# Constant loading and setup moved from the third phase into the first, a split first load in the contraction phase, and a new order of products in the output bank

A Trainium2 kernel in raw Bass, reviewed for correctness before it was run.

## The reference

~~~python
import numpy as np
import jax
import jax.numpy as jnp
def _softmax(x, axis=-1):
    return jax.nn.softmax(x, axis=axis)
def _gelu(x):
    return jax.nn.gelu(x, approximate=True)
def _silu(x):
    return jax.nn.silu(x)
def _sigmoid(x):
    return jax.nn.sigmoid(x)
def _layernorm(x, axis=-1, eps=1e-5):
    m = jnp.mean(x, axis=axis, keepdims=True)
    v = jnp.var(x, axis=axis, keepdims=True)
    return (x - m) / jnp.sqrt(v + eps)
def _scatter_add(tgt, idx, src, axis=0):
    return tgt.at[idx].add(src)
def _segment_sum(src, seg, n):
    return jax.ops.segment_sum(src, seg, n)
kernel_name = 'mk_conv_seq_d1_conv_nhwc128_f384e9'
def setup_inputs(seed: int = 0):
    np.random.seed(seed)
    _w = jnp.asarray
    def _rec_inputs():
        import jax
        import jax.numpy as jnp
        _gk = jax.random.key(seed)
        x = -0.000125 + 0.9999 * jax.random.normal(jax.random.fold_in(_gk, 1), (1, 512, 512, 128), jnp.float32)
        return x
    x = _rec_inputs()
    def _L0_conv_setup():
        import jax, jax.numpy as jnp
        import numpy as np
        B, N, D = (1, 512, 128)
        LN_EPS = 1e-05
        key = jax.random.key(seed)
        ks = jax.random.split(key, 9)
        s = 1.0 / np.sqrt(D)
        return {'pair_rep': jax.random.normal(ks[0], (B, N, N, D), dtype=jnp.float32), 'Wa': jax.random.normal(ks[1], (D, D), dtype=jnp.float32) * s, 'ba': jnp.zeros((D,), dtype=jnp.float32), 'Wb': jax.random.normal(ks[2], (D, D), dtype=jnp.float32) * s, 'bb': jnp.zeros((D,), dtype=jnp.float32), 'Wg': jax.random.normal(ks[3], (D, D), dtype=jnp.float32) * s, 'bg': jnp.zeros((D,), dtype=jnp.float32), 'Wo': jax.random.normal(ks[4], (D, D), dtype=jnp.float32) * s, 'bo': jnp.zeros((D,), dtype=jnp.float32), 'gamma': jnp.ones((D,), dtype=jnp.float32), 'beta': jnp.zeros((D,), dtype=jnp.float32)}
    _L0_conv_all = _L0_conv_setup()
    _L0_conv_in = {k: v for k, v in _L0_conv_all.items() if k in ('Wa', 'ba', 'Wb', 'bb', 'Wg', 'bg', 'Wo', 'bo', 'gamma', 'beta', )}
    del _L0_conv_all
    return {
        "x": x,
        "L0_conv_Wa": _L0_conv_in["Wa"],
        "L0_conv_ba": _L0_conv_in["ba"],
        "L0_conv_Wb": _L0_conv_in["Wb"],
        "L0_conv_bb": _L0_conv_in["bb"],
        "L0_conv_Wg": _L0_conv_in["Wg"],
        "L0_conv_bg": _L0_conv_in["bg"],
        "L0_conv_Wo": _L0_conv_in["Wo"],
        "L0_conv_bo": _L0_conv_in["bo"],
        "L0_conv_gamma": _L0_conv_in["gamma"],
        "L0_conv_beta": _L0_conv_in["beta"],
    }
def reference(x, L0_conv_Wa, L0_conv_ba, L0_conv_Wb, L0_conv_bb, L0_conv_Wg, L0_conv_bg, L0_conv_Wo, L0_conv_bo, L0_conv_gamma, L0_conv_beta):
    import jax
    import jax.numpy as jnp
    def _L0_conv_ref(pair_rep, Wa, ba, Wb, bb, Wg, bg, Wo, bo, gamma, beta):
        import jax, jax.numpy as jnp
        import numpy as np
        B, N, D = (1, 512, 128)
        LN_EPS = 1e-05
        a = pair_rep @ Wa + ba
        b = pair_rep @ Wb + bb
        g = jax.nn.sigmoid(pair_rep @ Wg + bg)
        update = jnp.einsum('bjic,bjkc->bikc', a, b)
        update = g * update
        update = update @ Wo + bo
        x = pair_rep + update
        mu = jnp.mean(x, axis=-1, keepdims=True)
        var = jnp.mean(jnp.square(x - mu), axis=-1, keepdims=True)
        return (x - mu) * jax.lax.rsqrt(var + LN_EPS) * gamma + beta
    def _gn(v, G=32, eps=1e-5):
        B_, H_, W_, C_ = v.shape
        g = v.reshape(B_, H_, W_, G, C_ // G)
        m = jnp.mean(g, axis=(1, 2, 4), keepdims=True)
        s = jnp.var(g, axis=(1, 2, 4), keepdims=True)
        return ((g - m) / jnp.sqrt(s + eps)).reshape(v.shape)
    def _ln_c(v, eps=1e-6):
        m = jnp.mean(v, axis=-1, keepdims=True)
        s = jnp.var(v, axis=-1, keepdims=True)
        return (v - m) / jnp.sqrt(s + eps)
    def _ln_t(v, eps=1e-5):
        m = jnp.mean(v, axis=-1, keepdims=True)
        s = jnp.var(v, axis=-1, keepdims=True)
        return (v - m) / jnp.sqrt(s + eps)
    def _to_tokens(v):
        B_, H_, W_, C_ = v.shape
        return v.reshape(B_, H_ * W_, C_)
    def _from_tokens(t, like):
        return t.reshape(like.shape)
    x = _L0_conv_ref(x, L0_conv_Wa, L0_conv_ba, L0_conv_Wb, L0_conv_bb, L0_conv_Wg, L0_conv_bg, L0_conv_Wo, L0_conv_bo, L0_conv_gamma, L0_conv_beta)
    return x
_drawn_inputs = setup_inputs
def setup_inputs(seed=0):
    import zlib
    import numpy as np
    out = dict(_drawn_inputs(seed))
    spreads = {'L0_conv_ba': (0.0, 0.1),
     'L0_conv_bb': (0.0, 0.1),
     'L0_conv_bg': (0.0, 0.1),
     'L0_conv_bo': (0.0, 0.8),
     'L0_conv_gamma': (1.0, 0.2),
     'L0_conv_beta': (0.0, 0.1)}
    factors = {}
    for name, (base, spread) in spreads.items():
        noise = np.random.default_rng([zlib.crc32(name.encode()), seed]).standard_normal(out[name].shape)
        drawn = base * np.exp(spread * noise) if base else spread * noise
        out[name] = jnp.asarray(drawn.astype(out[name].dtype))
    for name, factor in factors.items():
        out[name] = (out[name] * factor).astype(out[name].dtype)
    return out
~~~

## The kernel before

This version passed the check below.

~~~python
from contextlib import ExitStack
import numpy as np
import concourse.bass as bass
from concourse import mybir
from concourse.alu_op_type import AluOpType as ALU
F32 = mybir.dt.float32
F32R = mybir.dt.float32r
I32 = mybir.dt.int32
BF16 = mybir.dt.bfloat16
ACT = mybir.ActivationFunctionType
P = 128
N = 512
ROW_TILES = N // P
COL_BLOCK = 64
COL_BLOCKS = N // COL_BLOCK
UNITS = COL_BLOCKS * ROW_TILES
CHUNK_COLS = 16
QUARTERS = COL_BLOCK // CHUNK_COLS
CHUNK = CHUNK_COLS * P
CHUNKS = N * N // CHUNK
GROUP = 4
GROUPS = P // GROUP
RUN = GROUP * COL_BLOCK
PAD = 1024
EPS = 1e-5
def project(nc, xT, Wa, Wb, ba, bb, ab_scratch):
    PSUM_SLOTS = 4
    GCOLS = 4
    STEPS = COL_BLOCK // GCOLS
    QSTEPS = STEPS // QUARTERS
    with ExitStack() as ctx:
        sb = lambda name, shape, dt=F32: ctx.enter_context(nc.sbuf_tensor(name, shape, dt))
        sem = lambda name: ctx.enter_context(nc.semaphore(name))
        w_ab = sb("w_ab", [P, 2 * P])
        bias_ab = sb("bias_ab", [P, 2 * P])
        x_tile = sb("x_tile", [P, QUARTERS, CHUNK_COLS, P])
        stage = sb("stage", [P, 2, 2 * P, COL_BLOCK])
        ps = ctx.enter_context(nc.psum_tensor("ps_ab", [P, PSUM_SLOTS, GCOLS, 2 * P], F32))
        weights_in = sem("p1_weights_in")
        bias_in = sem("p1_bias_in")
        x_in = [sem(f"p1_x_in{q}") for q in range(QUARTERS)]
        products = sem("p1_products")
        staged = sem("p1_staged")
        stored = [sem(f"p1_stored{s}") for s in range(2)]
        block = ctx.enter_context(nc.Block())
        @block.sync
        def _(sp):
            sp.dma_start(w_ab[:, 0:P], Wa).then_inc(weights_in, 16)
            sp.dma_start(w_ab[:, P:2 * P], Wb).then_inc(weights_in, 16)
            sp.dma_start(bias_ab[:, 0:P], ba[None, :].to_broadcast([P, P])).then_inc(bias_in, 16)
            sp.dma_start(bias_ab[:, P:2 * P], bb[None, :].to_broadcast([P, P])).then_inc(bias_in, 16)
            def store(cb, jt, unit):
                sp.wait_ge(staged, STEPS * (unit + 1))
                for ab in range(2):
                    sp.dma_start(
                        ab_scratch[:, ab, cb, jt, :, :].rearrange("g p f -> p g f"),
                        stage[:, jt % 2, ab * P:(ab + 1) * P, :].rearrange("p (g c) i -> p g (c i)", c=GROUP),
                    ).then_inc(stored[jt % 2], 16)
            def unit_step(cb, jt, first):
                unit = cb * ROW_TILES + jt
                for q in range(QUARTERS):
                    if not first:
                        sp.wait_ge(products, STEPS * (unit - 1) + QSTEPS * (q + 1))
                    sp.dma_start(x_tile[:, q, :, :].rearrange("p a b -> p (a b)"),
                                 xT[cb * QUARTERS + (jt * (N // CHUNK_COLS) + q), :, :]).then_inc(x_in[q], 16)
                if not first:
                    if jt:
                        store(cb, jt - 1, unit - 1)
                    else:
                        store(cb - 1, ROW_TILES - 1, unit - 1)
            for jt in range(ROW_TILES):
                unit_step(0, jt, jt == 0)
            with sp.Fori(1, COL_BLOCKS) as cb:
                for jt in range(ROW_TILES):
                    unit_step(cb, jt, False)
            store(COL_BLOCKS - 1, ROW_TILES - 1, UNITS - 1)
            for s in range(2):
                sp.wait_ge(stored[s], 16 * UNITS)
        @block.tensor
        def _(pe):
            pe.wait_ge(weights_in, 32)
            def unit_step(unit, primed):
                for q in range(QUARTERS):
                    pe.wait_ge(x_in[q], 16 * (unit + 1))
                    for g in range(QSTEPS):
                        step = unit * STEPS + (q * QSTEPS + g)
                        if primed or q:
                            pe.wait_ge(staged, step - (PSUM_SLOTS - 1))
                        for i in range(GCOLS):
                            last = nc.tensor.matmul(ps[:, g, i, :], x_tile[:, q, g * GCOLS + i, :], w_ab[:, :],
                                                    start=i % 2 == 0, stop=True, skip_group_check=True)
                        last.then_inc(products, 1)
            for jt in range(ROW_TILES):
                unit_step(jt, jt > 0)
            with pe.Fori(1, COL_BLOCKS) as cb:
                for jt in range(ROW_TILES):
                    unit_step(cb * ROW_TILES + jt, True)
        @block.vector
        def _(dve):
            dve.wait_ge(bias_in, 32)
            def unit_step(unit, jt, primed):
                if primed:
                    dve.wait_ge(stored[jt % 2], 16 * (unit - jt % 2))
                for s in range(STEPS):
                    dve.wait_ge(products, unit * STEPS + (s + 1))
                    nc.vector.tensor_tensor(
                        stage[:, jt % 2, :, s * GCOLS:(s + 1) * GCOLS],
                        ps[:, s % PSUM_SLOTS, :, :].rearrange("p i c -> p c i"),
                        bias_ab[:, :].unsqueeze(2).to_broadcast([P, 2 * P, GCOLS]), ALU.add).then_inc(staged, 1)
            for jt in range(ROW_TILES):
                unit_step(jt, jt, jt >= 2)
            with dve.Fori(1, COL_BLOCKS) as cb:
                for jt in range(ROW_TILES):
                    unit_step(cb * ROW_TILES + jt, jt, True)
def contract(nc, ab_scratch, u_scratch):
    with ExitStack() as ctx:
        sb = lambda name, shape, dt=F32: ctx.enter_context(nc.sbuf_tensor(name, shape, dt))
        sem = lambda name: ctx.enter_context(nc.semaphore(name))
        group_ab = sb("group_ab", [P, 2, 2, COL_BLOCKS, ROW_TILES, GROUP, COL_BLOCK], F32R)
        high = sb("ab_high", [P, 2, 2, ROW_TILES, N], F32R)
        b_lows = sb("b_low", [P, 2, ROW_TILES, N], F32R)
        u_out = sb("u_out", [P, 2, ROW_TILES, N])
        ps = ctx.enter_context(nc.psum_tensor("ps_u", [P, 2, ROW_TILES, N], F32))
        loaded = [sem(f"p2_loaded{s}") for s in range(2)]
        highs = sem("p2_highs")
        lows = sem("p2_lows")
        products = sem("p2_products")
        evacuated = sem("p2_evacuated")
        stored = [sem(f"p2_stored{s}") for s in range(2)]
        block = ctx.enter_context(nc.Block())
        def raw(slot, ab, c):
            return group_ab[:, slot, ab, :, :, c, :]
        def by_block(rows):
            return rows.rearrange("p t (b i) -> p b t i", i=COL_BLOCK)
        @block.sync
        def _(sp):
            def load(group, slot):
                for ab in range(2):
                    sp.dma_start(
                        group_ab[:, slot, ab].rearrange("p b t c i -> p (b t) (c i)").bitcast(F32),
                        ab_scratch[group, ab].rearrange("b t p f -> p (b t) f")).then_inc(loaded[slot], 16)
            def store(group, c):
                channel = group * GROUP + c
                sp.wait_ge(evacuated, channel + 1)
                for kt in range(ROW_TILES):
                    sp.dma_start(
                        u_scratch[channel, :, kt * P:(kt + 1) * P, :].rearrange("t k r -> k t r"),
                        u_out[:, c % 2, kt, :].rearrange("p (t r) -> p t r", r=P)).then_inc(stored[c % 2], 16)
            def group_step(group, slot, more):
                for c in range(GROUP):
                    store(group, c)
                if more:
                    sp.wait_ge(products, GROUP * (group + 1))
                    load(group + 2, slot)
            load(0, 0)
            load(1, 1)
            with sp.Fori(0, GROUPS // 2 - 1) as it:
                for slot in range(2):
                    group_step(it * 2 + slot, slot, True)
            for slot in range(2):
                group_step(GROUPS - 2 + slot, slot, False)
            for s in range(2):
                sp.wait_ge(stored[s], 16 * ROW_TILES * P // 2)
        @block.scalar
        def _(act):
            def cut_high(group, slot, c, primed):
                if c == 0:
                    act.wait_ge(loaded[slot], 16 * group + (32 - 16 * slot))
                if primed:
                    act.wait_ge(products, group * GROUP + (c - 1))
                for ab in range(2):
                    nc.scalar.activation(by_block(high[:, c % 2, ab]), raw(slot, ab, c).bitcast(F32),
                                         ACT.Copy).then_inc(highs, 1)
            def evacuate(group, c, primed):
                act.wait_ge(products, group * GROUP + (c + 1))
                if primed:
                    act.wait_ge(stored[c % 2], 16 * ROW_TILES // 2 * (group * GROUP + c - c % 2))
                nc.scalar.activation(u_out[:, c % 2, :, :], ps[:, c % 2, :, :], ACT.Copy).then_inc(evacuated, 1)
            def group_step(group, slot, first, last):
                for c in range(GROUP):
                    evacuate(group, c, not (first and c < 2))
                    if c < 2:
                        cut_high(group, slot, c + 2, True)
                    elif not last:
                        cut_high(group + 1, 1 - slot, c - 2, True)
            cut_high(0, 0, 0, False)
            cut_high(0, 0, 1, False)
            for slot in range(2):
                group_step(slot, slot, slot == 0, False)
            with act.Fori(1, GROUPS // 2 - 1) as it:
                for slot in range(2):
                    group_step(it * 2 + slot, slot, False, False)
            for slot in range(2):
                group_step(GROUPS - 2 + slot, slot, False, slot == 1)
        @block.vector
        def _(dve):
            with dve.Fori(0, GROUPS // 2) as it:
                for slot in range(2):
                    for c in range(GROUP):
                        channel = it * (2 * GROUP) + (slot * GROUP + c)
                        for ab in range(2):
                            dve.wait_ge(highs, channel * 2 + (ab + 1))
                            low = by_block(b_lows[:, c % 2]) if ab else raw(slot, 0, c)
                            nc.vector.tensor_tensor(low, raw(slot, ab, c).bitcast(F32),
                                                    by_block(high[:, c % 2, ab]).bitcast(F32), ALU.subtract).then_inc(lows, 1)
        @block.tensor
        def _(pe):
            def channel_step(group, slot, c, primed):
                channel = group * GROUP + c
                pe.wait_ge(lows, channel * 2 + 2)
                if primed:
                    pe.wait_ge(evacuated, channel - 1)
                for kt in range(ROW_TILES):
                    columns = slice(kt * P, (kt + 1) * P)
                    for jt in range(ROW_TILES):
                        a_high = high[:, c % 2, 0, jt, :]
                        a_low = group_ab[:, slot, 0, :, jt, c, :]
                        b_high = high[:, c % 2, 1, jt, columns]
                        b_low = b_lows[:, c % 2, jt, columns]
                        acc = ps[:, c % 2, kt, :]
                        nc.tensor.matmul(acc, b_high, a_high, start=jt == 0, stop=False)
                        nc.tensor.matmul(acc, b_high, a_low, start=False, stop=False)
                        last = nc.tensor.matmul(acc, b_low, a_high, start=False, stop=jt == ROW_TILES - 1)
                last.then_inc(products, 1)
            for slot in range(2):
                for c in range(GROUP):
                    channel_step(slot, slot, c, slot > 0 or c >= 2)
            with pe.Fori(1, GROUPS // 2) as it:
                for slot in range(2):
                    for c in range(GROUP):
                        channel_step(it * 2 + slot, slot, c, True)
def finish(nc, xT, Wg, Wo, bg, bo, gamma, beta, u_scratch, out):
    RING = 3
    TILES = 4
    SUBS = CHUNK_COLS // TILES
    STEPS = CHUNKS * SUBS
    BODY = RING * SUBS
    LOOPS = STEPS // BODY
    BANKS = 6
    AHEAD = 2
    BETA_SPLIT = 3
    BATCH = 3
    BATCH_TILES = BATCH * TILES
    BATCHES = BODY // BATCH
    ROOT_ROUNDS = 3
    ROOT_SEED = float(0x5F3759DF)
    CHAIN = 8 + 3 * ROOT_ROUNDS - 1
    NORM_LAG, GAMMA_LAG, BETA_LAG = 5, 6, 7
    with ExitStack() as ctx:
        sb = lambda name, shape, dt=F32: ctx.enter_context(nc.sbuf_tensor(name, shape, dt))
        sem = lambda name: ctx.enter_context(nc.semaphore(name))
        w_g = sb("w_g", [P, P])
        w_o = sb("w_o", [P, P])
        ident = sb("ident", [P, P])
        bias_g = sb("bias_g", [P, 1])
        gamma_b = sb("gamma_b", [P, P])
        beta_b = sb("beta_b", [P, P])
        bo_rest = sb("bo_rest", [3, N])
        bo_part = sb("bo_part", [3, 3, N], BF16)
        bo_split = sb("bo_split", [3, N], BF16)
        bo_sum = sb("bo_sum", [3, N])
        ones3 = sb("ones3", [3, P], BF16)
        x_t = sb("x_t", [P, RING, SUBS, N])
        u_t = sb("u_t", [P, RING, SUBS, N])
        o_t = sb("o_t", [P, RING, CHUNK_COLS, P])
        gated = sb("gated", [P, SUBS, N])
        stats = sb("stats", [P, BATCHES, BATCH_TILES, 6])
        sums = sb("sums", [P, BATCHES, BATCH_TILES, 2])
        diff = sb("diff", [P, BATCHES, BATCH_TILES])
        sqdiff = sb("sqdiff", [P, BATCHES, BATCH_TILES])
        var_part = sb("var_part", [P, BATCHES, BATCH_TILES])
        var = sb("var", [P, BATCHES, BATCH_TILES])
        scale = sb("scale", [P, BATCHES, ROOT_ROUNDS + 1, BATCH_TILES])
        root = sb("root", [P, BATCHES, ROOT_ROUNDS, BATCH_TILES])
        residual = sb("residual", [P, BATCHES, ROOT_ROUNDS, BATCH_TILES])
        shift = sb("shift", [P, BATCHES, BATCH_TILES])
        ps_g = ctx.enter_context(nc.psum_tensor("ps_g", [P, 2, N], F32))
        ps_o = ctx.enter_context(nc.psum_tensor("ps_o", [P, BANKS, TILES, P], F32))
        consts_in = sem("p3_consts_in")
        setup = sem("p3_setup")
        bo_chain = sem("p3_bo_chain")
        consts_ready = sem("p3_consts_ready")
        x_in = [sem(f"p3_x_in{s}") for s in range(RING)]
        u_in = [sem(f"p3_u_in{s}") for s in range(RING)]
        gate_sums = sem("p3_gate_sums")
        gates = sem("p3_gates")
        gateds = sem("p3_gateds")
        outputs = sem("p3_outputs")
        chain = sem("p3_chain")
        shifts = sem("p3_shifts")
        normed = sem("p3_normed")
        scaled = sem("p3_scaled")
        finished_pool = sem("p3_finished_pool")
        finished_dve = sem("p3_finished_dve")
        stored = [sem(f"p3_stored{s}") for s in range(RING)]
        block = ctx.enter_context(nc.Block())
        def moved(lap, k, by):
            return lap + (k + by) // BODY, (k + by) % BODY
        def at_least(lap, k, bound):
            return not isinstance(lap, int) or lap * BODY + k >= bound
        def exists(lap, k, ahead):
            return not isinstance(lap, int) or lap * BODY + k + ahead < STEPS
        def run_steps(engine, body):
            for k in range(BODY):
                body(0, k)
            with engine.Fori(1, LOOPS) as lap:
                for k in range(BODY):
                    body(lap, k)
            for k in range(STEPS - LOOPS * BODY):
                body(LOOPS, k)
        def o_step(k):
            return o_t[:, k // SUBS, k % SUBS * TILES:(k % SUBS + 1) * TILES, :]
        @block.sync
        def _(sp):
            sp.dma_start(w_g[:, :], Wg).then_inc(consts_in, 16)
            sp.dma_start(w_o[:, :], Wo).then_inc(consts_in, 16)
            sp.dma_start(bias_g[:, :], bg[:, None]).then_inc(consts_in, 16)
            sp.dma_start(gamma_b[:, :], gamma[None, :].to_broadcast([P, P])).then_inc(consts_in, 16)
            sp.dma_start(beta_b[:, :], beta[None, :].to_broadcast([P, P])).then_inc(consts_in, 16)
            for t in range(TILES):
                sp.dma_start(bo_rest[:, t * P:(t + 1) * P], bo[None, :].to_broadcast([3, P])).then_inc(consts_in, 16)
            def load(chunk, slot):
                sp.dma_start(x_t[:, slot].rearrange("p a b -> p (a b)"), xT[chunk]).then_inc(x_in[slot], 16)
                sp.dma_start(u_t[:, slot].rearrange("p a b -> p (a b)"),
                             u_scratch[:, chunk, :]).then_inc(u_in[slot], 16)
            def store(chunk, slot):
                sp.wait_ge(finished_pool, SUBS * (chunk + 1))
                sp.wait_ge(finished_dve, SUBS * (chunk + 1))
                sp.dma_start(out[chunk], o_t[:, slot].rearrange("p a b -> p (a b)")).then_inc(stored[slot], 16)
            def reload(chunk, slot):
                sp.wait_ge(outputs, SUBS * (chunk + 1))
                load(chunk + RING, slot)
            for chunk in range(RING):
                load(chunk, chunk)
            reload(0, 0)
            reload(1, 1)
            with sp.Fori(0, (CHUNKS - 5) // RING) as lap:
                for slot in range(RING):
                    store(lap * RING + slot, slot)
                    reload(lap * RING + (slot + 2), (slot + 2) % RING)
            for chunk in range(CHUNKS - 5, CHUNKS):
                store(chunk, chunk % RING)
            for slot in range(RING):
                sp.wait_ge(stored[slot], 16 * len(range(slot, CHUNKS, RING)))
        @block.tensor
        def _(pe):
            pe.wait_ge(consts_in, 16 * (5 + TILES))
            pe.wait_ge(consts_ready, 2)
            def gate_product(lap, k):
                step = lap * BODY + k
                if k % SUBS == 0:
                    pe.wait_ge(x_in[k // SUBS], lap * 16 + 16)
                if at_least(lap, k, 2):
                    pe.wait_ge(gateds, step - 1)
                nc.tensor.matmul(ps_g[:, k % 2, :], w_g[:, :], x_t[:, k // SUBS, k % SUBS, :],
                                 start=True, stop=True).then_inc(gate_sums, 1)
            def output(lap, k):
                step = lap * BODY + k
                bank = k % BANKS
                if at_least(lap, k, BANKS):
                    pe.wait_ge(normed, step - (BANKS - 1))
                pe.wait_ge(gateds, step + 1)
                nc.tensor.matmul(ps_o[:, bank].rearrange("p t c -> p (t c)"), ones3[:, :], bo_split[:, :],
                                 start=True, stop=False, skip_group_check=True)
                for t in range(TILES):
                    acc = ps_o[:, bank, t, :]
                    rows = slice(t * P, (t + 1) * P)
                    nc.tensor.matmul(acc, x_t[:, k // SUBS, k % SUBS, rows], ident[:, :], is_transpose=True,
                                     start=False, stop=False, skip_group_check=True)
                    last = nc.tensor.matmul(acc, gated[:, k % SUBS, rows], w_o[:, :],
                                            start=False, stop=True, skip_group_check=True)
                last.then_inc(outputs, 1)
            def body(lap, k):
                output(lap, k)
                if exists(lap, k, AHEAD):
                    gate_product(*moved(lap, k, AHEAD))
            for k in range(AHEAD):
                gate_product(0, k)
            run_steps(pe, body)
        @block.scalar
        def _(act):
            act.wait_ge(consts_in, 16 * (5 + TILES))
            def sigmoid(lap, k):
                step = lap * BODY + k
                act.wait_ge(gate_sums, step + 1)
                nc.scalar.activation(ps_g[:, k % 2, :], ps_g[:, k % 2, :], ACT.Sigmoid,
                                     bias=bias_g[:, 0:1]).then_inc(gates, 1)
            def normalise(lap, k):
                batch = k // BATCH
                if k % BATCH == 0:
                    act.wait_ge(shifts, lap * BATCHES + (batch + 1))
                if k % SUBS == 0 and at_least(lap, k, BODY):
                    act.wait_ge(stored[k // SUBS], lap * 16)
                for t in range(TILES):
                    i = k % BATCH * TILES + t
                    last = nc.scalar.activation(o_step(k)[:, t, :], ps_o[:, k % BANKS, t, :], ACT.Identity,
                                                scale=scale[:, batch, ROOT_ROUNDS, i:i + 1],
                                                bias=shift[:, batch, i:i + 1])
                last.then_inc(normed, 1)
            def body(lap, k):
                if at_least(lap, k, NORM_LAG):
                    normalise(*moved(lap, k, -NORM_LAG))
                if exists(lap, k, AHEAD):
                    sigmoid(*moved(lap, k, AHEAD))
            for k in range(AHEAD):
                sigmoid(0, k)
            run_steps(act, body)
            for step in range(STEPS - NORM_LAG, STEPS):
                normalise(*moved(0, step, 0))
        @block.vector
        def _(dve):
            dve.wait_ge(consts_in, 16 * (5 + TILES))
            dve.wait_ge(consts_ready, 1)
            for i in range(3):
                nc.vector.tensor_copy(bo_part[:, i, :], bo_rest[:, :]).then_inc(bo_chain, 1)
                dve.wait_ge(bo_chain, 3 * i + 1)
                nc.vector.tensor_tensor(bo_rest[:, :], bo_rest[:, :], bo_part[:, i, :],
                                        ALU.subtract).then_inc(bo_chain, 1)
                if i == 0:
                    nc.vector.tensor_scalar(bo_sum[:, :], bo_part[:, 0, :], ident[0:3, 0:1], None,
                                            ALU.mult).then_inc(bo_chain, 1)
                else:
                    nc.vector.scalar_tensor_tensor(bo_sum[:, :], bo_part[:, i, :], ident[0:3, i:i + 1], bo_sum[:, :],
                                                   ALU.mult, ALU.add).then_inc(bo_chain, 1)
                dve.wait_ge(bo_chain, 3 * i + 3)
            nc.vector.tensor_copy(bo_split[:, :], bo_sum[:, :]).then_inc(consts_ready, 1)
            def gating(lap, k):
                step = lap * BODY + k
                slot, sub = k // SUBS, k % SUBS
                if sub == 0:
                    dve.wait_ge(u_in[slot], lap * 16 + 16)
                dve.wait_ge(gates, step + 1)
                if at_least(lap, k, SUBS):
                    dve.wait_ge(outputs, step - (SUBS - 1))
                nc.vector.tensor_tensor(gated[:, sub, :], ps_g[:, k % 2, :], u_t[:, slot, sub, :],
                                        ALU.mult).then_inc(gateds, 1)
            def statistics(lap, k, t):
                if t == 0:
                    dve.wait_ge(outputs, lap * BODY + (k + 1))
                return nc.vector.bn_stats(stats[:, k // BATCH, k % BATCH * TILES + t, :], ps_o[:, k % BANKS, t, :])
            def on_chain(lap, batch, count):
                dve.wait_ge(chain, lap * (CHAIN * BATCHES) + (CHAIN * batch + count))
            def differences(lap, b):
                on_chain(lap, b, 1)
                nc.vector.tensor_tensor(diff[:, b], stats[:, b, :, 1], stats[:, b, :, 4],
                                        ALU.subtract).then_inc(chain, 1)
                nc.vector.tensor_tensor(sums[:, b], stats[:, b, :, 1:3], stats[:, b, :, 4:6],
                                        ALU.add).then_inc(chain, 1)
            def squares(lap, b):
                on_chain(lap, b, 3)
                nc.vector.tensor_tensor(sqdiff[:, b], diff[:, b], diff[:, b], ALU.mult).then_inc(chain, 1)
                nc.vector.tensor_scalar(var_part[:, b], sums[:, b, :, 1], 4.0 / P, 4 * EPS,
                                        ALU.mult, ALU.add).then_inc(chain, 1)
            def variance(lap, b):
                on_chain(lap, b, 5)
                nc.vector.tensor_tensor(var[:, b], var_part[:, b], sqdiff[:, b], ALU.add).then_inc(chain, 1)
            def root_seed(lap, b):
                on_chain(lap, b, 6)
                nc.vector.tensor_scalar(scale[:, b, 0, :].bitcast(I32), var[:, b].bitcast(I32), -0.5, ROOT_SEED,
                                        ALU.mult, ALU.add).then_inc(chain, 1)
            def root_start(lap, b):
                on_chain(lap, b, 7)
                nc.vector.tensor_tensor(root[:, b, 0, :], var[:, b], scale[:, b, 0, :], ALU.mult).then_inc(chain, 1)
            def root_residual(lap, b, n):
                on_chain(lap, b, 8 + 3 * n)
                nc.vector.scalar_tensor_tensor(residual[:, b, n, :], root[:, b, n, :], -0.5, scale[:, b, n, :],
                                               ALU.mult, ALU.mult).then_inc(chain, 1)
            def root_update(lap, b, n):
                on_chain(lap, b, 9 + 3 * n)
                nc.vector.scalar_tensor_tensor(scale[:, b, n + 1, :], residual[:, b, n, :], 1.5, scale[:, b, n, :],
                                               ALU.add, ALU.mult).then_inc(chain, 1)
                if n + 1 < ROOT_ROUNDS:
                    nc.vector.scalar_tensor_tensor(root[:, b, n + 1, :], residual[:, b, n, :], 1.5, root[:, b, n, :],
                                                   ALU.add, ALU.mult).then_inc(chain, 1)
            def mean_shift(lap, b):
                on_chain(lap, b, CHAIN)
                nc.vector.scalar_tensor_tensor(shift[:, b], sums[:, b, :, 0], -0.5, scale[:, b, ROOT_ROUNDS, :],
                                               ALU.mult, ALU.mult).then_inc(shifts, 1)
            def add_beta(lap, k):
                dve.wait_ge(scaled, lap * BODY + (k + 1))
                tiles = o_step(k)[:, BETA_SPLIT:TILES, :]
                nc.vector.tensor_tensor(tiles, tiles,
                                        beta_b[:, :].unsqueeze(1).to_broadcast([P, TILES - BETA_SPLIT, P]),
                                        ALU.add).then_inc(finished_dve, 1)
            def gating_ahead(lap, k):
                if exists(lap, k, AHEAD):
                    gating(*moved(lap, k, AHEAD))
            def beta_behind(lap, k):
                if at_least(lap, k, BETA_LAG):
                    add_beta(*moved(lap, k, -BETA_LAG))
            def body(lap, k):
                old_lap, old_k = moved(lap, k, -BATCH)
                old = old_k // BATCH
                small = at_least(lap, k, BATCH)
                if k % BATCH == 0:
                    statistics(lap, k, 0)
                    if small:
                        root_start(old_lap, old)
                    statistics(lap, k, 1)
                    if small:
                        root_residual(old_lap, old, 0)
                    statistics(lap, k, 2)
                    if small:
                        root_update(old_lap, old, 0)
                    statistics(lap, k, 3)
                    if small:
                        root_residual(old_lap, old, 1)
                    gating_ahead(lap, k)
                    if small:
                        root_update(old_lap, old, 1)
                    beta_behind(lap, k)
                    if small:
                        root_residual(old_lap, old, 2)
                elif k % BATCH == 1:
                    statistics(lap, k, 0)
                    if small:
                        root_update(old_lap, old, 2)
                    statistics(lap, k, 1)
                    if small:
                        mean_shift(old_lap, old)
                    statistics(lap, k, 2)
                    statistics(lap, k, 3)
                    gating_ahead(lap, k)
                    beta_behind(lap, k)
                else:
                    for t in range(TILES):
                        last = statistics(lap, k, t)
                    last.then_inc(chain, 1)
                    gating_ahead(lap, k)
                    differences(lap, k // BATCH)
                    beta_behind(lap, k)
                    squares(lap, k // BATCH)
                    variance(lap, k // BATCH)
                    root_seed(lap, k // BATCH)
            for k in range(AHEAD):
                gating(0, k)
            for k in range(BODY):
                body(0, k)
            with dve.Fori(1, LOOPS) as lap:
                for k in range(BODY):
                    body(lap, k)
            for k in range(STEPS - LOOPS * BODY - 1):
                body(LOOPS, k)
            lap, k = moved(0, STEPS - 1, 0)
            b = k // BATCH
            old_lap, old_k = moved(lap, k, -BATCH)
            root_update(old_lap, old_k // BATCH, 2)
            mean_shift(old_lap, old_k // BATCH)
            for t in range(TILES):
                last = statistics(lap, k, t)
            last.then_inc(chain, 1)
            beta_behind(lap, k)
            differences(lap, b)
            squares(lap, b)
            variance(lap, b)
            root_seed(lap, b)
            root_start(lap, b)
            for n in range(ROOT_ROUNDS):
                root_residual(lap, b, n)
                root_update(lap, b, n)
            mean_shift(lap, b)
            for step in range(STEPS - BETA_LAG, STEPS):
                add_beta(*moved(0, step, 0))
        @block.gpsimd
        def _(pool):
            nc.gpsimd.memset(ident[:, :], 0.0).then_inc(setup, 1)
            nc.gpsimd.memset(ones3[:, :], 1.0).then_inc(setup, 1)
            pool.wait_ge(setup, 2)
            nc.gpsimd.affine_select(out=ident[:, :], in_=ident[:, :], compare_op=ALU.not_equal, fill=1.0, base=0,
                                    pattern=[[-1, P]], channel_multiplier=1).then_inc(consts_ready, 1)
            pool.wait_ge(consts_in, 16 * (5 + TILES))
            nc.gpsimd.tensor_scalar(gamma_b[:, :], gamma_b[:, :], 2.0, None, ALU.mult).then_inc(setup, 1)
            pool.wait_ge(setup, 3)
            def times_gamma(lap, k):
                pool.wait_ge(normed, lap * BODY + (k + 1))
                nc.gpsimd.tensor_tensor(o_step(k), o_step(k), gamma_b[:, :].unsqueeze(1).to_broadcast([P, TILES, P]),
                                        ALU.mult).then_inc(scaled, 1)
            def add_beta(lap, k):
                pool.wait_ge(scaled, lap * BODY + (k + 1))
                tiles = o_step(k)[:, 0:BETA_SPLIT, :]
                nc.gpsimd.tensor_tensor(tiles, tiles, beta_b[:, :].unsqueeze(1).to_broadcast([P, BETA_SPLIT, P]),
                                        ALU.add).then_inc(finished_pool, 1)
            def body(lap, k):
                if at_least(lap, k, GAMMA_LAG):
                    times_gamma(*moved(lap, k, -GAMMA_LAG))
                if at_least(lap, k, BETA_LAG):
                    add_beta(*moved(lap, k, -BETA_LAG))
            run_steps(pool, body)
            times_gamma(*moved(0, STEPS - GAMMA_LAG, 0))
            for step in range(STEPS - BETA_LAG, STEPS):
                if step + BETA_LAG - GAMMA_LAG + 1 < STEPS:
                    times_gamma(*moved(0, step + BETA_LAG - GAMMA_LAG + 1, 0))
                add_beta(*moved(0, step, 0))
def build(nc, xT, Wa, ba, Wb, bb, Wg, bg, Wo, bo, gamma, beta, out):
    ab_scratch = nc.dram_tensor("ab_scratch", [GROUPS, 2, COL_BLOCKS, ROW_TILES, P, RUN], F32, kind="Internal").ap()
    u_store = nc.dram_tensor("u_scratch", [P, N * N + PAD], F32, kind="Internal").ap()
    u_values = u_store[:, 0:N * N]
    project(nc, xT, Wa, Wb, ba, bb, ab_scratch)
    contract(nc, ab_scratch, u_values.rearrange("c (t k r) -> c t k r", t=ROW_TILES, k=N))
    finish(nc, xT, Wg, Wo, bg, bo, gamma, beta, u_values.rearrange("c (m f) -> c m f", m=CHUNKS), out)
_NAMES = ["L0_conv_Wa", "L0_conv_ba", "L0_conv_Wb", "L0_conv_bb", "L0_conv_Wg", "L0_conv_bg",
          "L0_conv_Wo", "L0_conv_bo", "L0_conv_gamma", "L0_conv_beta"]
def kernel(**inputs):
    import concourse.bacc as bacc
    from concourse.bass_utils import run_bass_kernel_spmd
    nc = bacc.Bacc("TRN2", target_bir_lowering=False, num_devices=1)
    x = np.asarray(inputs["x"])[0]
    blocks = N // CHUNK_COLS
    x = x.reshape(ROW_TILES, P, blocks, CHUNK_COLS, P).transpose(0, 2, 4, 3, 1)
    arrays = {"in_xT": np.ascontiguousarray(x).reshape(CHUNKS, P, CHUNK)}
    for name in _NAMES:
        arrays["in_" + name] = np.ascontiguousarray(inputs[name])
    args = [nc.dram_tensor(n, a.shape, mybir.dt.from_np(a.dtype), kind="ExternalInput").ap()
            for n, a in arrays.items()]
    out = nc.dram_tensor("out_dram", (CHUNKS, P, CHUNK), F32, kind="ExternalOutput").ap()
    build(nc, *args, out)
    r = run_bass_kernel_spmd(nc, [arrays], core_ids=[0])
    got = np.asarray(r.results[0]["out_dram"]).reshape(ROW_TILES, blocks, P, CHUNK_COLS, P)
    return np.ascontiguousarray(got.transpose(0, 2, 1, 3, 4)).reshape(1, N, N, P)
~~~

## The change

The change takes set-up work off the start of the second and third phases. The weights, identity, bias split and doubled gamma live in a `FinishConstants` object that outlasts all three phases. They are loaded and prepared by the scalar, GpSimd and vector engines while the projection runs. The contraction's first group arrives in three channel slices so the first channel can start sooner. The output bank is opened by the transposes of x, followed by one bias product and the gated products.

~~~diff
--- before.py
+++ after.py
@@ -22,9 +22,24 @@
 GROUPS = P // GROUP
 RUN = GROUP * COL_BLOCK
 PAD = 1024
 EPS = 1e-5
-def project(nc, xT, Wa, Wb, ba, bb, ab_scratch):
+class FinishConstants:
+    LOADS = 9
+    def __init__(self, nc, ctx):
+        sb = lambda name, shape, dt=F32: ctx.enter_context(nc.sbuf_tensor(name, shape, dt))
+        self.w_g = sb("w_g", [P, P])
+        self.w_o = sb("w_o", [P, P])
+        self.ident = sb("ident", [P, P])
+        self.bias_g = sb("bias_g", [P, 1])
+        self.gamma_b = sb("gamma_b", [P, P])
+        self.beta_b = sb("beta_b", [P, P])
+        self.ones3 = sb("ones3", [3, P], BF16)
+        self.bo_split = sb("bo_split", [3, N], BF16)
+        self.bo_rest = sb("bo_rest", [3, N])
+        self.bo_part = sb("bo_part", [3, 3, N], BF16)
+        self.bo_sum = sb("bo_sum", [3, N])
+def project(nc, xT, Wa, Wb, ba, bb, ab_scratch, c, Wg, Wo, bg, bo, gamma, beta):
     PSUM_SLOTS = 4
     GCOLS = 4
     STEPS = COL_BLOCK // GCOLS
     QSTEPS = STEPS // QUARTERS
@@ -41,8 +56,12 @@
         x_in = [sem(f"p1_x_in{q}") for q in range(QUARTERS)]
         products = sem("p1_products")
         staged = sem("p1_staged")
         stored = [sem(f"p1_stored{s}") for s in range(2)]
+        consts_in = sem("consts_in")
+        setup = sem("consts_setup")
+        identity_ready = sem("identity_ready")
+        bo_chain = sem("bo_chain")
         block = ctx.enter_context(nc.Block())
         @block.sync
         def _(sp):
             sp.dma_start(w_ab[:, 0:P], Wa).then_inc(weights_in, 16)
@@ -94,8 +113,29 @@
                 unit_step(jt, jt > 0)
             with pe.Fori(1, COL_BLOCKS) as cb:
                 for jt in range(ROW_TILES):
                     unit_step(cb * ROW_TILES + jt, True)
+        @block.scalar
+        def _(act):
+            act.dma_start(c.w_g[:, :], Wg).then_inc(consts_in, 16)
+            act.dma_start(c.w_o[:, :], Wo).then_inc(consts_in, 16)
+            act.dma_start(c.bias_g[:, :], bg[:, None]).then_inc(consts_in, 16)
+            act.dma_start(c.gamma_b[:, :], gamma[None, :].to_broadcast([P, P])).then_inc(consts_in, 16)
+            act.dma_start(c.beta_b[:, :], beta[None, :].to_broadcast([P, P])).then_inc(consts_in, 16)
+            for t in range(N // P):
+                act.dma_start(c.bo_rest[:, t * P:(t + 1) * P],
+                              bo[None, :].to_broadcast([3, P])).then_inc(consts_in, 16)
+            act.wait_ge(consts_in, 16 * c.LOADS)
+        @block.gpsimd
+        def _(pool):
+            nc.gpsimd.memset(c.ident[:, :], 0.0).then_inc(setup, 1)
+            nc.gpsimd.memset(c.ones3[:, :], 1.0).then_inc(setup, 1)
+            pool.wait_ge(setup, 2)
+            nc.gpsimd.affine_select(out=c.ident[:, :], in_=c.ident[:, :], compare_op=ALU.not_equal, fill=1.0,
+                                    base=0, pattern=[[-1, P]], channel_multiplier=1).then_inc(identity_ready, 1)
+            pool.wait_ge(consts_in, 16 * c.LOADS)
+            nc.gpsimd.tensor_scalar(c.gamma_b[:, :], c.gamma_b[:, :], 2.0, None, ALU.mult).then_inc(setup, 1)
+            pool.wait_ge(setup, 3)
         @block.vector
         def _(dve):
             dve.wait_ge(bias_in, 32)
             def unit_step(unit, jt, primed):
@@ -106,14 +146,32 @@
                     nc.vector.tensor_tensor(
                         stage[:, jt % 2, :, s * GCOLS:(s + 1) * GCOLS],
                         ps[:, s % PSUM_SLOTS, :, :].rearrange("p i c -> p c i"),
                         bias_ab[:, :].unsqueeze(2).to_broadcast([P, 2 * P, GCOLS]), ALU.add).then_inc(staged, 1)
+            def split_bo():
+                dve.wait_ge(consts_in, 16 * c.LOADS)
+                dve.wait_ge(identity_ready, 1)
+                for i in range(3):
+                    nc.vector.tensor_copy(c.bo_part[:, i, :], c.bo_rest[:, :]).then_inc(bo_chain, 1)
+                    dve.wait_ge(bo_chain, 3 * i + 1)
+                    nc.vector.tensor_tensor(c.bo_rest[:, :], c.bo_rest[:, :], c.bo_part[:, i, :],
+                                            ALU.subtract).then_inc(bo_chain, 1)
+                    if i == 0:
+                        nc.vector.tensor_scalar(c.bo_sum[:, :], c.bo_part[:, 0, :], c.ident[0:3, 0:1], None,
+                                                ALU.mult).then_inc(bo_chain, 1)
+                    else:
+                        nc.vector.scalar_tensor_tensor(c.bo_sum[:, :], c.bo_part[:, i, :], c.ident[0:3, i:i + 1],
+                                                       c.bo_sum[:, :], ALU.mult, ALU.add).then_inc(bo_chain, 1)
+                    dve.wait_ge(bo_chain, 3 * i + 3)
+                nc.vector.tensor_copy(c.bo_split[:, :], c.bo_sum[:, :]).then_inc(bo_chain, 1)
             for jt in range(ROW_TILES):
                 unit_step(jt, jt, jt >= 2)
+            split_bo()
             with dve.Fori(1, COL_BLOCKS) as cb:
                 for jt in range(ROW_TILES):
                     unit_step(cb * ROW_TILES + jt, jt, True)
 def contract(nc, ab_scratch, u_scratch):
+    FIRST_LOADS = [slice(0, 1), slice(1, 2), slice(2, 4)]
     with ExitStack() as ctx:
         sb = lambda name, shape, dt=F32: ctx.enter_context(nc.sbuf_tensor(name, shape, dt))
         sem = lambda name: ctx.enter_context(nc.semaphore(name))
         group_ab = sb("group_ab", [P, 2, 2, COL_BLOCKS, ROW_TILES, GROUP, COL_BLOCK], F32R)
@@ -121,8 +179,9 @@
         b_lows = sb("b_low", [P, 2, ROW_TILES, N], F32R)
         u_out = sb("u_out", [P, 2, ROW_TILES, N])
         ps = ctx.enter_context(nc.psum_tensor("ps_u", [P, 2, ROW_TILES, N], F32))
         loaded = [sem(f"p2_loaded{s}") for s in range(2)]
+        first_loaded = [sem(f"p2_first_loaded{n}") for n in range(len(FIRST_LOADS))]
         highs = sem("p2_highs")
         lows = sem("p2_lows")
         products = sem("p2_products")
         evacuated = sem("p2_evacuated")
@@ -151,9 +210,14 @@
                     store(group, c)
                 if more:
                     sp.wait_ge(products, GROUP * (group + 1))
                     load(group + 2, slot)
-            load(0, 0)
+            for n, channels in enumerate(FIRST_LOADS):
+                for ab in range(2):
+                    sp.dma_start(
+                        group_ab[:, 0, ab, :, :, channels, :].rearrange("p b t c i -> p (b t) (c i)").bitcast(F32),
+                        ab_scratch[0, ab].rearrange("b t p (c i) -> p (b t) c i", c=GROUP)[
+                            :, :, channels, :].rearrange("p u c i -> p u (c i)")).then_inc(first_loaded[n], 16)
             load(1, 1)
             with sp.Fori(0, GROUPS // 2 - 1) as it:
                 for slot in range(2):
                     group_step(it * 2 + slot, slot, True)
@@ -163,10 +227,14 @@
                 sp.wait_ge(stored[s], 16 * ROW_TILES * P // 2)
         @block.scalar
         def _(act):
             def cut_high(group, slot, c, primed):
-                if c == 0:
-                    act.wait_ge(loaded[slot], 16 * group + (32 - 16 * slot))
+                if isinstance(group, int) and group == 0:
+                    for n, channels in enumerate(FIRST_LOADS):
+                        if channels.start == c:
+                            act.wait_ge(first_loaded[n], 32)
+                elif c == 0:
+                    act.wait_ge(loaded[slot], 16 * group + 16 * slot)
                 if primed:
                     act.wait_ge(products, group * GROUP + (c - 1))
                 for ab in range(2):
                     nc.scalar.activation(by_block(high[:, c % 2, ab]), raw(slot, ab, c).bitcast(F32),
@@ -228,9 +296,9 @@
             with pe.Fori(1, GROUPS // 2) as it:
                 for slot in range(2):
                     for c in range(GROUP):
                         channel_step(it * 2 + slot, slot, c, True)
-def finish(nc, xT, Wg, Wo, bg, bo, gamma, beta, u_scratch, out):
+def finish(nc, xT, c, u_scratch, out):
     RING = 3
     TILES = 4
     SUBS = CHUNK_COLS // TILES
     STEPS = CHUNKS * SUBS
@@ -248,19 +316,8 @@
     NORM_LAG, GAMMA_LAG, BETA_LAG = 5, 6, 7
     with ExitStack() as ctx:
         sb = lambda name, shape, dt=F32: ctx.enter_context(nc.sbuf_tensor(name, shape, dt))
         sem = lambda name: ctx.enter_context(nc.semaphore(name))
-        w_g = sb("w_g", [P, P])
-        w_o = sb("w_o", [P, P])
-        ident = sb("ident", [P, P])
-        bias_g = sb("bias_g", [P, 1])
-        gamma_b = sb("gamma_b", [P, P])
-        beta_b = sb("beta_b", [P, P])
-        bo_rest = sb("bo_rest", [3, N])
-        bo_part = sb("bo_part", [3, 3, N], BF16)
-        bo_split = sb("bo_split", [3, N], BF16)
-        bo_sum = sb("bo_sum", [3, N])
-        ones3 = sb("ones3", [3, P], BF16)
         x_t = sb("x_t", [P, RING, SUBS, N])
         u_t = sb("u_t", [P, RING, SUBS, N])
         o_t = sb("o_t", [P, RING, CHUNK_COLS, P])
         gated = sb("gated", [P, SUBS, N])
@@ -275,12 +332,8 @@
         residual = sb("residual", [P, BATCHES, ROOT_ROUNDS, BATCH_TILES])
         shift = sb("shift", [P, BATCHES, BATCH_TILES])
         ps_g = ctx.enter_context(nc.psum_tensor("ps_g", [P, 2, N], F32))
         ps_o = ctx.enter_context(nc.psum_tensor("ps_o", [P, BANKS, TILES, P], F32))
-        consts_in = sem("p3_consts_in")
-        setup = sem("p3_setup")
-        bo_chain = sem("p3_bo_chain")
-        consts_ready = sem("p3_consts_ready")
         x_in = [sem(f"p3_x_in{s}") for s in range(RING)]
         u_in = [sem(f"p3_u_in{s}") for s in range(RING)]
         gate_sums = sem("p3_gate_sums")
         gates = sem("p3_gates")
@@ -311,15 +364,8 @@
         def o_step(k):
             return o_t[:, k // SUBS, k % SUBS * TILES:(k % SUBS + 1) * TILES, :]
         @block.sync
         def _(sp):
-            sp.dma_start(w_g[:, :], Wg).then_inc(consts_in, 16)
-            sp.dma_start(w_o[:, :], Wo).then_inc(consts_in, 16)
-            sp.dma_start(bias_g[:, :], bg[:, None]).then_inc(consts_in, 16)
-            sp.dma_start(gamma_b[:, :], gamma[None, :].to_broadcast([P, P])).then_inc(consts_in, 16)
-            sp.dma_start(beta_b[:, :], beta[None, :].to_broadcast([P, P])).then_inc(consts_in, 16)
-            for t in range(TILES):
-                sp.dma_start(bo_rest[:, t * P:(t + 1) * P], bo[None, :].to_broadcast([3, P])).then_inc(consts_in, 16)
             def load(chunk, slot):
                 sp.dma_start(x_t[:, slot].rearrange("p a b -> p (a b)"), xT[chunk]).then_inc(x_in[slot], 16)
                 sp.dma_start(u_t[:, slot].rearrange("p a b -> p (a b)"),
                              u_scratch[:, chunk, :]).then_inc(u_in[slot], 16)
@@ -343,32 +389,30 @@
             for slot in range(RING):
                 sp.wait_ge(stored[slot], 16 * len(range(slot, CHUNKS, RING)))
         @block.tensor
         def _(pe):
-            pe.wait_ge(consts_in, 16 * (5 + TILES))
-            pe.wait_ge(consts_ready, 2)
             def gate_product(lap, k):
                 step = lap * BODY + k
                 if k % SUBS == 0:
                     pe.wait_ge(x_in[k // SUBS], lap * 16 + 16)
                 if at_least(lap, k, 2):
                     pe.wait_ge(gateds, step - 1)
-                nc.tensor.matmul(ps_g[:, k % 2, :], w_g[:, :], x_t[:, k // SUBS, k % SUBS, :],
+                nc.tensor.matmul(ps_g[:, k % 2, :], c.w_g[:, :], x_t[:, k // SUBS, k % SUBS, :],
                                  start=True, stop=True).then_inc(gate_sums, 1)
             def output(lap, k):
                 step = lap * BODY + k
                 bank = k % BANKS
                 if at_least(lap, k, BANKS):
                     pe.wait_ge(normed, step - (BANKS - 1))
                 pe.wait_ge(gateds, step + 1)
-                nc.tensor.matmul(ps_o[:, bank].rearrange("p t c -> p (t c)"), ones3[:, :], bo_split[:, :],
-                                 start=True, stop=False, skip_group_check=True)
+                rows = [slice(t * P, (t + 1) * P) for t in range(TILES)]
                 for t in range(TILES):
-                    acc = ps_o[:, bank, t, :]
-                    rows = slice(t * P, (t + 1) * P)
-                    nc.tensor.matmul(acc, x_t[:, k // SUBS, k % SUBS, rows], ident[:, :], is_transpose=True,
-                                     start=False, stop=False, skip_group_check=True)
-                    last = nc.tensor.matmul(acc, gated[:, k % SUBS, rows], w_o[:, :],
+                    nc.tensor.matmul(ps_o[:, bank, t, :], x_t[:, k // SUBS, k % SUBS, rows[t]], c.ident[:, :],
+                                     is_transpose=True, start=t == 0, stop=False, skip_group_check=True)
+                nc.tensor.matmul(ps_o[:, bank].rearrange("p t c -> p (t c)"), c.ones3[:, :], c.bo_split[:, :],
+                                 start=False, stop=False, skip_group_check=True)
+                for t in range(TILES):
+                    last = nc.tensor.matmul(ps_o[:, bank, t, :], gated[:, k % SUBS, rows[t]], c.w_o[:, :],
                                             start=False, stop=True, skip_group_check=True)
                 last.then_inc(outputs, 1)
             def body(lap, k):
                 output(lap, k)
@@ -378,14 +422,13 @@
                 gate_product(0, k)
             run_steps(pe, body)
         @block.scalar
         def _(act):
-            act.wait_ge(consts_in, 16 * (5 + TILES))
             def sigmoid(lap, k):
                 step = lap * BODY + k
                 act.wait_ge(gate_sums, step + 1)
                 nc.scalar.activation(ps_g[:, k % 2, :], ps_g[:, k % 2, :], ACT.Sigmoid,
-                                     bias=bias_g[:, 0:1]).then_inc(gates, 1)
+                                     bias=c.bias_g[:, 0:1]).then_inc(gates, 1)
             def normalise(lap, k):
                 batch = k // BATCH
                 if k % BATCH == 0:
                     act.wait_ge(shifts, lap * BATCHES + (batch + 1))
@@ -408,23 +451,8 @@
             for step in range(STEPS - NORM_LAG, STEPS):
                 normalise(*moved(0, step, 0))
         @block.vector
         def _(dve):
-            dve.wait_ge(consts_in, 16 * (5 + TILES))
-            dve.wait_ge(consts_ready, 1)
-            for i in range(3):
-                nc.vector.tensor_copy(bo_part[:, i, :], bo_rest[:, :]).then_inc(bo_chain, 1)
-                dve.wait_ge(bo_chain, 3 * i + 1)
-                nc.vector.tensor_tensor(bo_rest[:, :], bo_rest[:, :], bo_part[:, i, :],
-                                        ALU.subtract).then_inc(bo_chain, 1)
-                if i == 0:
-                    nc.vector.tensor_scalar(bo_sum[:, :], bo_part[:, 0, :], ident[0:3, 0:1], None,
-                                            ALU.mult).then_inc(bo_chain, 1)
-                else:
-                    nc.vector.scalar_tensor_tensor(bo_sum[:, :], bo_part[:, i, :], ident[0:3, i:i + 1], bo_sum[:, :],
-                                                   ALU.mult, ALU.add).then_inc(bo_chain, 1)
-                dve.wait_ge(bo_chain, 3 * i + 3)
-            nc.vector.tensor_copy(bo_split[:, :], bo_sum[:, :]).then_inc(consts_ready, 1)
             def gating(lap, k):
                 step = lap * BODY + k
                 slot, sub = k // SUBS, k % SUBS
                 if sub == 0:
@@ -479,9 +507,9 @@
             def add_beta(lap, k):
                 dve.wait_ge(scaled, lap * BODY + (k + 1))
                 tiles = o_step(k)[:, BETA_SPLIT:TILES, :]
                 nc.vector.tensor_tensor(tiles, tiles,
-                                        beta_b[:, :].unsqueeze(1).to_broadcast([P, TILES - BETA_SPLIT, P]),
+                                        c.beta_b[:, :].unsqueeze(1).to_broadcast([P, TILES - BETA_SPLIT, P]),
                                         ALU.add).then_inc(finished_dve, 1)
             def gating_ahead(lap, k):
                 if exists(lap, k, AHEAD):
                     gating(*moved(lap, k, AHEAD))
@@ -562,24 +590,16 @@
             for step in range(STEPS - BETA_LAG, STEPS):
                 add_beta(*moved(0, step, 0))
         @block.gpsimd
         def _(pool):
-            nc.gpsimd.memset(ident[:, :], 0.0).then_inc(setup, 1)
-            nc.gpsimd.memset(ones3[:, :], 1.0).then_inc(setup, 1)
-            pool.wait_ge(setup, 2)
-            nc.gpsimd.affine_select(out=ident[:, :], in_=ident[:, :], compare_op=ALU.not_equal, fill=1.0, base=0,
-                                    pattern=[[-1, P]], channel_multiplier=1).then_inc(consts_ready, 1)
-            pool.wait_ge(consts_in, 16 * (5 + TILES))
-            nc.gpsimd.tensor_scalar(gamma_b[:, :], gamma_b[:, :], 2.0, None, ALU.mult).then_inc(setup, 1)
-            pool.wait_ge(setup, 3)
             def times_gamma(lap, k):
                 pool.wait_ge(normed, lap * BODY + (k + 1))
-                nc.gpsimd.tensor_tensor(o_step(k), o_step(k), gamma_b[:, :].unsqueeze(1).to_broadcast([P, TILES, P]),
+                nc.gpsimd.tensor_tensor(o_step(k), o_step(k), c.gamma_b[:, :].unsqueeze(1).to_broadcast([P, TILES, P]),
                                         ALU.mult).then_inc(scaled, 1)
             def add_beta(lap, k):
                 pool.wait_ge(scaled, lap * BODY + (k + 1))
                 tiles = o_step(k)[:, 0:BETA_SPLIT, :]
-                nc.gpsimd.tensor_tensor(tiles, tiles, beta_b[:, :].unsqueeze(1).to_broadcast([P, BETA_SPLIT, P]),
+                nc.gpsimd.tensor_tensor(tiles, tiles, c.beta_b[:, :].unsqueeze(1).to_broadcast([P, BETA_SPLIT, P]),
                                         ALU.add).then_inc(finished_pool, 1)
             def body(lap, k):
                 if at_least(lap, k, GAMMA_LAG):
                     times_gamma(*moved(lap, k, -GAMMA_LAG))
@@ -594,11 +614,14 @@
 def build(nc, xT, Wa, ba, Wb, bb, Wg, bg, Wo, bo, gamma, beta, out):
     ab_scratch = nc.dram_tensor("ab_scratch", [GROUPS, 2, COL_BLOCKS, ROW_TILES, P, RUN], F32, kind="Internal").ap()
     u_store = nc.dram_tensor("u_scratch", [P, N * N + PAD], F32, kind="Internal").ap()
     u_values = u_store[:, 0:N * N]
-    project(nc, xT, Wa, Wb, ba, bb, ab_scratch)
-    contract(nc, ab_scratch, u_values.rearrange("c (t k r) -> c t k r", t=ROW_TILES, k=N))
-    finish(nc, xT, Wg, Wo, bg, bo, gamma, beta, u_values.rearrange("c (m f) -> c m f", m=CHUNKS), out)
+    ctx = ExitStack()
+    with ctx:
+        c = FinishConstants(nc, ctx)
+        project(nc, xT, Wa, Wb, ba, bb, ab_scratch, c, Wg, Wo, bg, bo, gamma, beta)
+        contract(nc, ab_scratch, u_values.rearrange("c (t k r) -> c t k r", t=ROW_TILES, k=N))
+        finish(nc, xT, c, u_values.rearrange("c (m f) -> c m f", m=CHUNKS), out)
 _NAMES = ["L0_conv_Wa", "L0_conv_ba", "L0_conv_Wb", "L0_conv_bb", "L0_conv_Wg", "L0_conv_bg",
           "L0_conv_Wo", "L0_conv_bo", "L0_conv_gamma", "L0_conv_beta"]
 def kernel(**inputs):
     import concourse.bacc as bacc
~~~

## The check

The check is the build for the chip, then a run in the instruction-level simulator with its race detector on. The run must end, and the outputs must be finite and agree with the reference within bounds. The ways it can end:

A. it passes
B. a data race: two accesses to the same memory (SBUF, PSUM or DRAM) that nothing orders, a PSUM bank conflict among them
C. a semaphore race: a wait that different increments can meet, or an increment or clear that is not ordered with a wait and can change what the wait sees
D. deadlock or hang: instructions wait on each other for ever, whether the build finds the cycle, the simulator stops, or the run times out
E. NaN or inf turns up in an output or on the way
F. wrong values: finite, but they differ from the reference by more than the check allows
G. a read of memory that was never written or still holds another tile's data, or an access out of bounds
H. the build refuses the kernel: no space, an operand or instruction that the hardware rules do not allow, or a check of the builder such as low-precision accumulation
I. the chip stops the program with an error

## The review, before the run

**SBUF space.** The constants are now live during `contract`.
- `group_ab` is 128 KiB per partition, `high` 32, `b_lows` 16 and `u_out` 16, which makes 192 KiB.
- The constants add five 512-byte tiles, `bias_g`, `ones3` 256, `bo_split` 1024, `bo_rest` 2048, `bo_part` 3072 and `bo_sum` 2048. That is about 10.8 KiB.
- The sum is about 203 KiB. The Trainium skill's SBUF page gives about 208 KiB usable, so it fits with roughly 5 KiB spare.

**Output bank.**
- The transpose for `t == 0` has `start=t == 0`. It clears the written-bits of the whole 2 KiB bank and sets columns 0–127.
- Transposes 1–3 find clear bits, overwrite and set them. The 512-column bias product then adds everywhere, and the four gated products add after it.
- This needs an fp32 transpose to set the bits. The Trainium skill's PSUM page says it does, unlike a 2-byte one.
- The bank-wide clear is already relied on in `project` by `start=i % 2 == 0`. The old version already accumulated fp32 transposes with `start=False`.
- Reuse of the bank is still guarded by `pe.wait_ge(normed, step - (BANKS - 1))`.

**Constants crossing phases.** `finish` no longer waits for them, so the end of the first block must order them.
- DMAs: act waits `consts_in` to 16 × 9 = 144. There are 5 + 4 loads.
- `ident`: the vector engine waits `identity_ready`.
- `ones3`: covered by `pool.wait_ge(setup, 2)`. Doubled `gamma_b`: covered by `pool.wait_ge(setup, 3)`.
- `bo_split`: its copy raises `bo_chain` to 10 and nothing waits for 10. The vector engine then runs 28 more units in order, and sync waits for their `staged` increments before the block ends. The kernel already trusts a later increment to cover earlier vector work: `bn_stats` calls without an increment are read after the last one's `chain`.

**`bo_chain` counts.** The three rounds reach 1, 3, then 4, 6, then 7, 9. The waits are `3 * i + 1` and `3 * i + 3`, so they match.

**Deadlock in `project`.** The constant loads wait for nothing. Pool needs only its own work and `consts_in`. `split_bo` needs only those two engines, so it delays the projection but cannot close a cycle.

**First load in `contract`.**
- Each slice makes two DMAs, so each `first_loaded[n]` ends at 32, and act waits for 32.
- Channels 0, 1 and 2 match a slice start. Channel 3 is covered by the wait at channel 2 on the same engine.
- The source `"b t p (c i) -> p (b t) c i"` and the destination both become `[128, 32, 64n]`, with mergeable strides (1024 = 4 × 256 in the destination; 64 = 1 × 64 in both).

**`loaded` counts.**
- Slot 0 first receives group 2: 16·2 + 0 = 32. Group 30 needs 480, which is 15 loads of 32.
- Slot 1: group 1 needs 32, and group 31 needs 512, which is 16 loads of 32.
- Symbolic groups never reach the `group == 0` branch and start at group 2.

**Interleaved bytes.** The DMA for channels 2–3 may land while the vector engine writes the low part into `raw(0, 0, 0)`. The 256-byte runs are disjoint. The old kernel already had PE reading one channel's `a_low` while the vector engine wrote the next channel's, so exact strided overlap was already accepted for engine accesses.

**Slot reuse.** Group 2's load follows `sp.wait_ge(products, GROUP * (group + 1))`. That wait leads back through `lows` and `highs` to the `first_loaded` waits.

**Names and arguments.** `finish` has no other local `c`, and every removed name is replaced. `project` and `finish` are called in the order of their signatures.

**Numerics.** Only the order of fp32 additions changes. The three-part bf16 split of `bo` is unchanged.

**Least trusted place.** The transpose-first order in `output` deserves the least trust. If a transpose did not set the bits, the bias product would overwrite x. Next come the unwaited last `bo_chain` increment and the SBUF margin.

Chances: A 86%, B 3%, C 2%, D 1%, E 1%, F 3%, G 1%, H 3%, I 0%.

Forecast: A

## The result

The version passed the check.

## Why

The version passed, so the build accepted it, the race detector reported nothing and the outputs were within bounds. The mechanisms below are read from the code. None of the slips named was run.

**Output bank.** `start=t == 0` clears the written-bits of the whole bank once. Transposes 1 to 3 then find clear bits, overwrite and set them. The 512-column product of `c.ones3` and `c.bo_split` adds to all four column blocks, and the gated products add after it.

The PSUM page cited in the review says an fp32 transpose sets the bits, while 2-byte ones did not. With `start=True` on every transpose, the last would have cleared the bits of columns 0 to 383. The bias product would then have overwritten x there, giving finite wrong values.

**Constants read without a wait in `finish`.** Semaphore chains order every reader, apart from the last write of `bo_split`, which is treated below.
- Tensor engine: it reads `w_g`, `w_o`, `ident`, `ones3` and `bo_split`. In `contract` it passes `pe.wait_ge(lows, channel * 2 + 2)`. The vector engine raises `lows` only after `split_bo`, which waited for `consts_in` at 16 × 9 = 144 and for `identity_ready`. Pool raises `identity_ready` after `pool.wait_ge(setup, 2)`, which covers `ones3`.
- Scalar engine: it reads `bias_g` and itself waited for 144.
- Pool: it reads `gamma_b` and `beta_b`, after its own waits for 144 and for `setup` at 3.
- Vector engine: it reads `beta_b`, after its own wait for 144.

The final copy into `bo_split` raises `bo_chain` to 10, which nobody awaits. Its cover is that later vector increments follow it in order.

**Semaphore counts in `contract`.** Group 0 no longer counts on `loaded[0]`, so the wait became `16 * group + 16 * slot`. Slot 0 needs 32 at group 2, its first load there, and 480 at group 30, its fifteenth. Slot 1 needs 32 at group 1 and 512 at group 31, its sixteenth.

Had the old `32 - 16 * slot` stayed, slot 0 would have needed 64 at group 2. Only 32 could have arrived, because group 4's load waits for group 2's products. That would have been a deadlock.

**First loads.** Each slice has its own `first_loaded[n]`, raised by two DMAs to 32, and the scalar engine waits for 32 when `channels.start == c`. Channel 3 is covered by the wait made at channel 2. With one semaphore for all slices, a wait for 32 could have been met by a mixture of slices.

The vector engine's low part in `raw(slot, 0, c)` can be written while a later slice is still arriving. The bytes interleave in runs of 256 bytes (512 for the slice of two channels) and are disjoint. The race detector raised no objection.

**Space.** `contract` holds 192 KiB per partition plus 11,012 bytes of constants, about 202.8 KiB. The build accepted it.

**What the evidence does not settle.** The pass does not separate the semaphore chains from whatever the end of a block does to order the phases. No time is shown, so whether the overlap gains anything is open.

## On a chip

A simulator pass leaves open whether a chip's fp32 transposes set the written-bits just as `output` needs; the same PSUM page reports a measurement that they do, but no chip run of this kernel is shown. It also leaves open whether a later vector increment always implies that the un-awaited copy into `bo_split` has landed; that rests on the code's in-order vector stream, and nothing shown measures it. A third open point is the split load: the slices of channels 0 and 1 land in 256-byte runs, and the Trainium skill's "DMA: Bandwidth & Descriptors" says that transfers below 512 bytes are done by read-modify-write. It does not say which bytes that touches, so whether the low part written into the neighbouring run is safe on a chip is not shown.

## The review in hindsight

The forecast of A was right. The deciding step was the output bank: the review followed the clear, the four transposes, the bias product and the gated products column by column. It found a property the new order needs, that an fp32 transpose sets the bits. The counts for `loaded` and `first_loaded` and the SBUF sum also hold up when redone.

One argument was weaker than the code allows. The review wrote that "the end of the first block must order them", although no printed line shows what the end of a block orders. A chain of printed waits was available. The vector engine passes `consts_in` and `identity_ready` in `split_bo`, later raises `lows`, and the tensor engine waits for `lows` throughout `contract`. The other readers waited in `project` themselves. Tracing that chain would have closed the suspicion by lines alone, apart from the final `bo_split` copy.

On the interleaved load, it noted that the older precedent covered "engine accesses" only, so a DMA landing beside an engine's write remained an inference, which the run bears out in the simulator only.

## What to carry to other kernels

When setup moves into an earlier phase and its waits disappear from the reader, trace for each reading engine a chain of waits back to every writer, instead of trusting the phase boundary. When one load of a ring is taken off its semaphore, recompute every later threshold at the first and last trip of each slot. When the product that opens a PSUM bank changes, follow the written-bits column by column, and check that the new opener clears once and that its kind of write sets the bits.
